# Rebalancing the Mamba scan pipeline: which states ACT prepares, the depths of the da, hb and hc rings, the ACT schedule, and the Pool multiply by C

A Trainium2 kernel in raw Bass, reviewed for correctness before it was run.

## The reference

~~~python
import numpy as np
import jax
import jax.numpy as jnp
def _softmax(x, axis=-1):
    return jax.nn.softmax(x, axis=axis)
def _gelu(x):
    return jax.nn.gelu(x, approximate=True)
def _silu(x):
    return jax.nn.silu(x)
def _sigmoid(x):
    return jax.nn.sigmoid(x)
def _layernorm(x, axis=-1, eps=1e-05):
    m = jnp.mean(x, axis=axis, keepdims=True)
    v = jnp.var(x, axis=axis, keepdims=True)
    return (x - m) / jnp.sqrt(v + eps)
def _scatter_add(tgt, idx, src, axis=0):
    return tgt.at[idx].add(src)
def _segment_sum(src, seg, n):
    return jax.ops.segment_sum(src, seg, n)
kernel_name = 'mk_sandwich_d1_jaxref_r8_2f03ac'
def setup_inputs(seed: int=0):
    np.random.seed(seed)
    _w = jnp.asarray
    def _L0_attn_setup():
        import jax, jax.numpy as jnp
        import numpy as np
        D_MODEL = 128
        D_STATE = 16
        D_CONV = 4
        EXPAND = 2
        D_INNER = EXPAND * D_MODEL
        DT_RANK = (D_MODEL + 15) // 16
        BATCH = 2
        SEQ = 256
        EPS = 1e-05
        def _mamba_params(key, scale=0.02):
            ks = jax.random.split(key, 8)
            n = lambda k, s: jax.random.normal(k, s, jnp.float32) * scale
            return {'Win': n(ks[0], (2 * D_INNER, D_MODEL)), 'convw': n(ks[1], (D_INNER, 1, D_CONV)), 'convb': n(ks[2], (D_INNER,)), 'Wx': n(ks[3], (DT_RANK + 2 * D_STATE, D_INNER)), 'Wdt': n(ks[4], (D_INNER, DT_RANK)), 'bdt': n(ks[5], (D_INNER,)), 'Alog': jnp.log(jnp.tile(jnp.arange(1, D_STATE + 1, dtype=jnp.float32), (D_INNER, 1))), 'D': jnp.ones((D_INNER,), jnp.float32), 'Wout': n(ks[6], (D_MODEL, D_INNER))}
        def _mamba(x, Win, convw, convb, Wx, Wdt, bdt, Alog, Dp, Wout):
            B, L, _ = x.shape
            xz = jnp.einsum('bld,ed->ble', x, Win)
            u, z = jnp.split(xz, 2, axis=-1)
            uc = jnp.transpose(u, (0, 2, 1))
            uc = jnp.pad(uc, ((0, 0), (0, 0), (D_CONV - 1, 0)))
            uc = jax.lax.conv_general_dilated(uc, convw, (1,), 'VALID', feature_group_count=D_INNER)
            uc = uc + convb[None, :, None]
            u = jax.nn.silu(jnp.transpose(uc, (0, 2, 1)))
            xdbl = jnp.einsum('bld,ed->ble', u, Wx)
            dtr, Bm, Cm = jnp.split(xdbl, [DT_RANK, DT_RANK + D_STATE], axis=-1)
            dt = jax.nn.softplus(jnp.einsum('blr,dr->bld', dtr, Wdt) + bdt)
            A = -jnp.exp(Alog)
            def step(h, ins):
                dt_t, u_t, B_t, C_t = ins
                h = jnp.exp(dt_t[..., None] * A) * h + (dt_t * u_t)[..., None] * B_t[:, None, :]
                y_t = jnp.einsum('bdn,bn->bd', h, C_t)
                return (h, y_t)
            h0 = jnp.zeros((B, D_INNER, D_STATE), jnp.float32)
            xs = (jnp.moveaxis(dt, 1, 0), jnp.moveaxis(u, 1, 0), jnp.moveaxis(Bm, 1, 0), jnp.moveaxis(Cm, 1, 0))
            _, ys = jax.lax.scan(step, h0, xs)
            y = jnp.moveaxis(ys, 0, 1) + u * Dp
            y = y * jax.nn.silu(z)
            return jnp.einsum('bld,ed->ble', y, Wout)
        key = jax.random.key(seed)
        kx, kf, kb = jax.random.split(key, 3)
        inp = {'x': jax.random.normal(kx, (BATCH, SEQ, D_MODEL), jnp.float32), 'norm_g': jnp.ones((D_MODEL,), jnp.float32), 'norm_b': jnp.zeros((D_MODEL,), jnp.float32)}
        for pfx, k in (('f', kf), ('b', kb)):
            for name, v in _mamba_params(k).items():
                inp[f'{pfx}_{name}'] = v
        return inp
    _L0_attn_in = _L0_attn_setup()
    def _L0_ffn_setup():
        import jax, jax.numpy as jnp
        import numpy as np
        HID = 128
        NH = 16
        NKV = 4
        HD = HID // NH
        E = 8
        TOPK = 2
        FFN = 256
        EPS = 1e-05
        THETA = 10000.0
        def _rmsnorm(x, w):
            var = jnp.mean(x * x, axis=-1, keepdims=True)
            return x * jax.lax.rsqrt(var + EPS) * w
        def _rope_tables(S):
            inv_freq = 1.0 / THETA ** (jnp.arange(0, HD, 2, dtype=jnp.float32) / HD)
            freqs = jnp.arange(S, dtype=jnp.float32)[:, None] * inv_freq[None, :]
            emb = jnp.concatenate([freqs, freqs], axis=-1)
            return (jnp.cos(emb), jnp.sin(emb))
        def _apply_rope(t, cos, sin):
            t1, t2 = jnp.split(t, 2, axis=-1)
            rot = jnp.concatenate([-t2, t1], axis=-1)
            return t * cos[None, :, None, :] + rot * sin[None, :, None, :]
        key = jax.random.key(seed)
        ks = jax.random.split(key, 6)
        B, S = (1, 256)
        x = jax.random.normal(ks[0], (B, S, HID), dtype=jnp.float32)
        wqkv = jax.random.normal(ks[1], ((NH + 2 * NKV) * HD, HID), dtype=jnp.float32) * 0.02
        wo = jax.random.normal(ks[2], (HID, NH * HD), dtype=jnp.float32) * 0.02
        gate_w = jax.random.normal(ks[3], (E, HID), dtype=jnp.float32) * 0.02
        w13 = jax.random.normal(ks[4], (E, 2 * FFN, HID), dtype=jnp.float32) * 0.02
        w2 = jax.random.normal(ks[5], (E, HID, FFN), dtype=jnp.float32) * 0.02
        return {'x': x, 'ln1_w': jnp.ones((HID,), jnp.float32), 'ln2_w': jnp.ones((HID,), jnp.float32), 'wqkv': wqkv, 'wo': wo, 'gate_w': gate_w, 'w13': w13, 'w2': w2}
    _L0_ffn_in = _L0_ffn_setup()
    _d = {'L0_attn_x': _L0_attn_in['x'], 'L0_attn_norm_g': _L0_attn_in['norm_g'], 'L0_attn_norm_b': _L0_attn_in['norm_b'], 'L0_attn_f_Win': _L0_attn_in['f_Win'], 'L0_attn_f_convw': _L0_attn_in['f_convw'], 'L0_attn_f_convb': _L0_attn_in['f_convb'], 'L0_attn_f_Wx': _L0_attn_in['f_Wx'], 'L0_attn_f_Wdt': _L0_attn_in['f_Wdt'], 'L0_attn_f_bdt': _L0_attn_in['f_bdt'], 'L0_attn_f_Alog': _L0_attn_in['f_Alog'], 'L0_attn_f_D': _L0_attn_in['f_D'], 'L0_attn_f_Wout': _L0_attn_in['f_Wout'], 'L0_attn_b_Win': _L0_attn_in['b_Win'], 'L0_attn_b_convw': _L0_attn_in['b_convw'], 'L0_attn_b_convb': _L0_attn_in['b_convb'], 'L0_attn_b_Wx': _L0_attn_in['b_Wx'], 'L0_attn_b_Wdt': _L0_attn_in['b_Wdt'], 'L0_attn_b_bdt': _L0_attn_in['b_bdt'], 'L0_attn_b_Alog': _L0_attn_in['b_Alog'], 'L0_attn_b_D': _L0_attn_in['b_D'], 'L0_attn_b_Wout': _L0_attn_in['b_Wout'], 'L0_ffn_ln1_w': _L0_ffn_in['ln1_w'], 'L0_ffn_ln2_w': _L0_ffn_in['ln2_w'], 'L0_ffn_wqkv': _L0_ffn_in['wqkv'], 'L0_ffn_wo': _L0_ffn_in['wo'], 'L0_ffn_gate_w': _L0_ffn_in['gate_w'], 'L0_ffn_w13': _L0_ffn_in['w13'], 'L0_ffn_w2': _L0_ffn_in['w2']}
    _x0 = _d['L0_attn_x']
    _d['L0_attn_x'] = jax.random.normal(jax.random.fold_in(jax.random.key(seed), 1), (8, 512, 128), dtype=_x0.dtype)
    del _x0
    return _d
def reference(L0_attn_x, L0_attn_norm_g, L0_attn_norm_b, L0_attn_f_Win, L0_attn_f_convw, L0_attn_f_convb, L0_attn_f_Wx, L0_attn_f_Wdt, L0_attn_f_bdt, L0_attn_f_Alog, L0_attn_f_D, L0_attn_f_Wout, L0_attn_b_Win, L0_attn_b_convw, L0_attn_b_convb, L0_attn_b_Wx, L0_attn_b_Wdt, L0_attn_b_bdt, L0_attn_b_Alog, L0_attn_b_D, L0_attn_b_Wout, L0_ffn_ln1_w, L0_ffn_ln2_w, L0_ffn_wqkv, L0_ffn_wo, L0_ffn_gate_w, L0_ffn_w13, L0_ffn_w2):
    def _L0_attn_ref(x, norm_g, norm_b, f_Win, f_convw, f_convb, f_Wx, f_Wdt, f_bdt, f_Alog, f_D, f_Wout, b_Win, b_convw, b_convb, b_Wx, b_Wdt, b_bdt, b_Alog, b_D, b_Wout):
        import jax, jax.numpy as jnp
        import numpy as np
        D_MODEL = 128
        D_STATE = 16
        D_CONV = 4
        EXPAND = 2
        D_INNER = EXPAND * D_MODEL
        DT_RANK = (D_MODEL + 15) // 16
        BATCH = 2
        SEQ = 256
        EPS = 1e-05
        def _mamba_params(key, scale=0.02):
            ks = jax.random.split(key, 8)
            n = lambda k, s: jax.random.normal(k, s, jnp.float32) * scale
            return {'Win': n(ks[0], (2 * D_INNER, D_MODEL)), 'convw': n(ks[1], (D_INNER, 1, D_CONV)), 'convb': n(ks[2], (D_INNER,)), 'Wx': n(ks[3], (DT_RANK + 2 * D_STATE, D_INNER)), 'Wdt': n(ks[4], (D_INNER, DT_RANK)), 'bdt': n(ks[5], (D_INNER,)), 'Alog': jnp.log(jnp.tile(jnp.arange(1, D_STATE + 1, dtype=jnp.float32), (D_INNER, 1))), 'D': jnp.ones((D_INNER,), jnp.float32), 'Wout': n(ks[6], (D_MODEL, D_INNER))}
        def _mamba(x, Win, convw, convb, Wx, Wdt, bdt, Alog, Dp, Wout):
            B, L, _ = x.shape
            xz = jnp.einsum('bld,ed->ble', x, Win)
            u, z = jnp.split(xz, 2, axis=-1)
            uc = jnp.transpose(u, (0, 2, 1))
            uc = jnp.pad(uc, ((0, 0), (0, 0), (D_CONV - 1, 0)))
            uc = jax.lax.conv_general_dilated(uc, convw, (1,), 'VALID', feature_group_count=D_INNER)
            uc = uc + convb[None, :, None]
            u = jax.nn.silu(jnp.transpose(uc, (0, 2, 1)))
            xdbl = jnp.einsum('bld,ed->ble', u, Wx)
            dtr, Bm, Cm = jnp.split(xdbl, [DT_RANK, DT_RANK + D_STATE], axis=-1)
            dt = jax.nn.softplus(jnp.einsum('blr,dr->bld', dtr, Wdt) + bdt)
            A = -jnp.exp(Alog)
            def step(h, ins):
                dt_t, u_t, B_t, C_t = ins
                h = jnp.exp(dt_t[..., None] * A) * h + (dt_t * u_t)[..., None] * B_t[:, None, :]
                y_t = jnp.einsum('bdn,bn->bd', h, C_t)
                return (h, y_t)
            h0 = jnp.zeros((B, D_INNER, D_STATE), jnp.float32)
            xs = (jnp.moveaxis(dt, 1, 0), jnp.moveaxis(u, 1, 0), jnp.moveaxis(Bm, 1, 0), jnp.moveaxis(Cm, 1, 0))
            _, ys = jax.lax.scan(step, h0, xs)
            y = jnp.moveaxis(ys, 0, 1) + u * Dp
            y = y * jax.nn.silu(z)
            return jnp.einsum('bld,ed->ble', y, Wout)
        mu = jnp.mean(x, axis=-1, keepdims=True)
        var = jnp.var(x, axis=-1, keepdims=True)
        xn = (x - mu) * jax.lax.rsqrt(var + EPS) * norm_g + norm_b
        y_fwd = _mamba(xn, f_Win, f_convw, f_convb, f_Wx, f_Wdt, f_bdt, f_Alog, f_D, f_Wout)
        y_bwd = _mamba(jnp.flip(xn, axis=1), b_Win, b_convw, b_convb, b_Wx, b_Wdt, b_bdt, b_Alog, b_D, b_Wout)
        y_bwd = jnp.flip(y_bwd, axis=1)
        return x + y_fwd + y_bwd
    def _L0_ffn_ref(x, ln1_w, ln2_w, wqkv, wo, gate_w, w13, w2):
        import jax, jax.numpy as jnp
        import numpy as np
        HID = 128
        NH = 16
        NKV = 4
        HD = HID // NH
        E = 8
        TOPK = 2
        FFN = 256
        EPS = 1e-05
        THETA = 10000.0
        def _rmsnorm(x, w):
            var = jnp.mean(x * x, axis=-1, keepdims=True)
            return x * jax.lax.rsqrt(var + EPS) * w
        def _rope_tables(S):
            inv_freq = 1.0 / THETA ** (jnp.arange(0, HD, 2, dtype=jnp.float32) / HD)
            freqs = jnp.arange(S, dtype=jnp.float32)[:, None] * inv_freq[None, :]
            emb = jnp.concatenate([freqs, freqs], axis=-1)
            return (jnp.cos(emb), jnp.sin(emb))
        def _apply_rope(t, cos, sin):
            t1, t2 = jnp.split(t, 2, axis=-1)
            rot = jnp.concatenate([-t2, t1], axis=-1)
            return t * cos[None, :, None, :] + rot * sin[None, :, None, :]
        B, S, _ = x.shape
        h = _rmsnorm(x, ln1_w)
        qkv = jnp.einsum('bsh,oh->bso', h, wqkv)
        q = qkv[..., :NH * HD].reshape(B, S, NH, HD)
        k = qkv[..., NH * HD:(NH + NKV) * HD].reshape(B, S, NKV, HD)
        v = qkv[..., (NH + NKV) * HD:].reshape(B, S, NKV, HD)
        cos, sin = _rope_tables(S)
        q = _apply_rope(q, cos, sin)
        k = _apply_rope(k, cos, sin)
        groups = NH // NKV
        k = jnp.repeat(k, groups, axis=2)
        v = jnp.repeat(v, groups, axis=2)
        scale = HD ** (-0.5)
        scores = jnp.einsum('bqhd,bkhd->bhqk', q, k) * scale
        causal = jnp.tril(jnp.ones((S, S), dtype=bool))
        scores = jnp.where(causal[None, None], scores, jnp.finfo(scores.dtype).min)
        probs = jax.nn.softmax(scores, axis=-1)
        attn = jnp.einsum('bhqk,bkhd->bqhd', probs, v).reshape(B, S, NH * HD)
        x = x + jnp.einsum('bso,ho->bsh', attn, wo)
        h = _rmsnorm(x, ln2_w).reshape(-1, HID)
        T = h.shape[0]
        logits = jnp.einsum('th,eh->te', h, gate_w)
        rprobs = jax.nn.softmax(logits.astype(jnp.float32), axis=-1)
        topw, topi = jax.lax.top_k(rprobs, TOPK)
        topw = topw / jnp.sum(topw, axis=-1, keepdims=True)
        wfull = jnp.zeros((T, E), jnp.float32).at[jnp.arange(T)[:, None], topi].set(topw)
        wfull = wfull.astype(h.dtype)
        out = jnp.zeros((T, HID), h.dtype)
        for e in range(E):
            w1 = w13[e, :FFN]
            w3 = w13[e, FFN:]
            g = jax.nn.silu(h @ w1.T) * (h @ w3.T)
            out = out + jnp.einsum('tf,hf->th', g, w2[e]) * wfull[:, e:e + 1]
        return x + out.reshape(B, S, HID)
    x = L0_attn_x
    x = x + _layernorm(_L0_attn_ref(_layernorm(x, axis=-1), L0_attn_norm_g, L0_attn_norm_b, L0_attn_f_Win, L0_attn_f_convw, L0_attn_f_convb, L0_attn_f_Wx, L0_attn_f_Wdt, L0_attn_f_bdt, L0_attn_f_Alog, L0_attn_f_D, L0_attn_f_Wout, L0_attn_b_Win, L0_attn_b_convw, L0_attn_b_convb, L0_attn_b_Wx, L0_attn_b_Wdt, L0_attn_b_bdt, L0_attn_b_Alog, L0_attn_b_D, L0_attn_b_Wout), axis=-1)
    x = x + _layernorm(_L0_ffn_ref(_layernorm(x, axis=-1), L0_ffn_ln1_w, L0_ffn_ln2_w, L0_ffn_wqkv, L0_ffn_wo, L0_ffn_gate_w, L0_ffn_w13, L0_ffn_w2), axis=-1)
    return x
_drawn_inputs = setup_inputs
def setup_inputs(seed=0):
    import zlib
    import numpy as np
    out = dict(_drawn_inputs(seed))
    spreads = {'L0_attn_norm_g': (1.0, 0.6),
     'L0_attn_norm_b': (0.0, 0.8),
     'L0_attn_f_D': (1.0, 0.6),
     'L0_attn_b_D': (1.0, 0.6),
     'L0_ffn_ln1_w': (1.0, 0.6),
     'L0_ffn_ln2_w': (1.0, 0.6)}
    factors = {'L0_attn_f_Win': 8.0,
     'L0_attn_f_convw': 8.0,
     'L0_attn_f_convb': 8.0,
     'L0_attn_f_Wx': 8.0,
     'L0_attn_f_Wdt': 8.0,
     'L0_attn_f_bdt': 8.0,
     'L0_attn_f_Alog': 8.0,
     'L0_attn_f_Wout': 8.0,
     'L0_attn_b_Win': 8.0,
     'L0_attn_b_convw': 8.0,
     'L0_attn_b_convb': 8.0,
     'L0_attn_b_Wx': 8.0,
     'L0_attn_b_Wdt': 8.0,
     'L0_attn_b_bdt': 8.0,
     'L0_attn_b_Alog': 8.0,
     'L0_attn_b_Wout': 8.0,
     'L0_ffn_wqkv': 8.0,
     'L0_ffn_wo': 8.0,
     'L0_ffn_gate_w': 8.0,
     'L0_ffn_w13': 8.0,
     'L0_ffn_w2': 8.0}
    for name, (base, spread) in spreads.items():
        noise = np.random.default_rng([zlib.crc32(name.encode()), seed]).standard_normal(out[name].shape)
        drawn = base * np.exp(spread * noise) if base else spread * noise
        out[name] = jnp.asarray(drawn.astype(out[name].dtype))
    for name, factor in factors.items():
        out[name] = (out[name] * factor).astype(out[name].dtype)
    return out
~~~

## The kernel before

This version passed the check below.

Parts that the change does not touch are left out, as marked.

~~~python
from contextlib import ExitStack
import numpy as np
import concourse.bass as bass
from concourse import mybir
ALU = mybir.AluOpType
ACT = mybir.ActivationFunctionType
F32 = mybir.dt.float32
BF16 = mybir.dt.bfloat16
F16 = mybir.dt.float16
P = 128
NB = 8
SEQ = 512
DM = 128
TC = SEQ // P
DI = 256
NH2 = DI // P
NS = 16
NTAP = 4
DTR = 8
NDIR = 2
STEPS = NS * NH2
EPS = 1e-5
C_FIRST = 4
LAG_Y = 5
SPLIT_ROWS = 3 * 32
DT_ROW = 96
class Counts:
    def __init__(self):
        self.per, self.ahead = {}, {}
    def add(self, sem, per, credited):
        self.per[sem.name], self.ahead[sem.name] = per, per if credited else 0
    def __call__(self, sem, b, c):
        per, ahead = self.per[sem.name], self.ahead[sem.name]
        assert c >= 1 or (ahead and c > -per), (sem.name, c)
        value = b * per + c + ahead
        assert not isinstance(value, int) or value > 0, (sem.name, b, c)
        return value
    def in_register(self, eng, sem, b, c):
        value = self(sem, b, c)
        return value if isinstance(value, int) else eng.to_reg(value)
def is_first(b):
    return isinstance(b, int) and b == 0
BY_ACT = (3, 5, 7, 9, 11)
BY_DVE = tuple(n for n in range(NS) if n not in BY_ACT)
NA, ND = len(BY_ACT), len(BY_DVE)
NGROUP = 4
PER_GROUP = NS // NGROUP
LAG_N = 2
def mamba_phase(nc, sems, x, x1, cscr, w):
    with ExitStack() as ctx:
        def sb(name, shape, dt=F32):
            return ctx.enter_context(nc.sbuf_tensor(name, shape, dt))
        def pb(name, shape):
            return ctx.enter_context(nc.psum_tensor(name, shape, F32))
        count = Counts()
        credited = {e: [] for e in ("sync", "tensor", "scalar", "vector", "gpsimd")}
        def sig(name, per, producer=None):
            s = sems.enter_context(nc.semaphore(name))
            count.add(s, per, producer is not None)
            if producer is not None:
                credited[producer].append((s, per))
            return s
        ident = sb("ident", [P, P])
        win_u = sb("win_u", [P, NDIR, DI])
        win_z = sb("win_z", [P, NDIR, DI])
        wu = sb("wu", [P, NDIR, NTAP, DI])
        wx = sb("wx", [P, NDIR, NH2, P])
        wdt = sb("wdt", [P, NDIR, DI])
        wout = sb("wout", [P, NDIR, NH2, DM])
        col = sb("col", [P, NDIR, NH2, 3])
        a_neg = sb("a_neg", [P, NDIR, NH2, NS])
        ncol = sb("ncol", [P, 2])
        sel = sb("sel", [SPLIT_ROWS, NS, P], BF16)
        mhalf = sb("mhalf", [P, 2, TC])
        eps = sb("eps", [P, TC])
        xin = sb("xin", [P, TC, DM])
        xln = sb("xln", [P, TC, DM])
        xres = sb("xres", [P, 2, TC, DM])
        xn = sb("xn", [P, TC, DM])
        stats = sb("stats", [P, 2, TC, 6])
        mv = sb("mv", [P, 2, TC, 2])
        rstd = sb("rstd", [P, 2, TC])
        ln_var = sb("ln_var", [P, 2, TC])
        ln_r = sb("ln_r", [P, 2, TC])
        xpad = sb("xpad", [P, NDIR, NTAP - 1 + SEQ])
        u = sb("u", [P, NH2, SEQ])
        sz = sb("sz", [P, NDIR, TC, DI])
        xd = sb("xd", [P, SEQ])
        st = sb("st", [SPLIT_ROWS, NDIR, SEQ], BF16)
        rem = sb("rem", [SPLIT_ROWS, SEQ])
        mid2 = sb("mid2", [32, SEQ], BF16)
        t_abs = sb("t_abs", [P, SEQ])
        t_ln = sb("t_ln", [P, NH2, SEQ])
        t_relu = sb("t_relu", [P, NH2, SEQ])
        dt = sb("dt", [P, NDIR, NH2, SEQ])
        dtu = sb("dtu", [P, NDIR, NH2, SEQ])
        diag_d = sb("diag_d", [P, NDIR, NH2, P])
        dtut = sb("dtut", [P, NDIR, TC, DI])
        bt = sb("bt", [P, NDIR, TC, NS])
        cb = sb("cb", [P, NS, SEQ])
        yg = sb("yg", [P, TC, DI])
        ygt = sb("ygt", [P, NDIR, NH2, SEQ])
        res = sb("res", [P, TC, DM])
        x1t = sb("x1t", [P, TC, DM])
        NDA, NHB, NHC, NTB = 4, 4, 4, 3
        da = sb("da", [P, NDA, NH2, SEQ])
        hb = sb("hb", [P, NHB, NH2 * SEQ])
        hc = sb("hc", [P, NHC, NH2, SEQ])
        dbut = sb("dbut", [P, NTB, TC, DI])
        sel32 = dbut[0:SPLIT_ROWS, 0:2].rearrange("r a c n -> r (a c n)").rearrange("r (n p) -> r n p", p=P)
        dbu = pb("dbu", [P, 2, NH2, SEQ])
        yp = pb("yp", [P, TC, DI])
        wp = pb("wp", [P, 2, SEQ])
        weights_loaded = sems.enter_context(nc.semaphore("weights_loaded"))
        taps_folded = sems.enter_context(nc.semaphore("taps_folded"))
        sel_cast = sems.enter_context(nc.semaphore("sel_cast"))
        a_ready = sems.enter_context(nc.semaphore("a_ready"))
        consts_set = sems.enter_context(nc.semaphore("consts_set"))
        da_zeroed = sems.enter_context(nc.semaphore("da_zeroed"))
        diag_set = sems.enter_context(nc.semaphore("diag_set"))
        x_loaded = sig("x_loaded", 16)
        x_kept = sig("x_kept", 32, "sync")
        c_written = sig("c_written", 32, "sync")
        c_group = [sig(f"c_group{g}", 32, "sync") for g in range(NGROUP)]
        x1_stored = sig("x1_stored", 16, "sync")
        xt_ready = sig("xt_ready", 1, "tensor")
        u_ready = sig("u_ready", 4)
        z_ready = sig("z_ready", 4, "tensor")
        xd_ready = sig("xd_ready", 2, "tensor")
        dtp_ready = sig("dtp_ready", 4, "tensor")
        b_ready = sig("b_ready", NDIR * NS, "tensor")
        bt_ready = sig("bt_ready", 2, "tensor")
        dtut_ready = sig("dtut_ready", 2, "tensor")
        y_added = sig("y_added", NDIR * (NS + 1), "tensor")
        ygt_ready = sig("ygt_ready", 4, "tensor")
        out_ready = sig("out_ready", 1, "tensor")
        xpad_done = sig("xpad_done", 2)
        silu_done = sig("silu_done", 8)
# ... lines 139 to 156 left out
        rem_done = sig("rem_done", 2, "gpsimd")
        hc_done = sig("hc_done", NDIR * NS, "gpsimd")
        block = ctx.enter_context(nc.Block())
        weights = ((ident, "ident"), (win_u, "win_u"), (win_z, "win_z"), (wu, "tap_w"), (wx, "wx"),
# ... lines 161 to 182 left out
        def sp_c_load(sp, b, d, g):
            written = count.in_register(sp, c_written, b, 16 * d + 16)
            used = count.in_register(sp, hc_done, b, NS * (d - 1) + PER_GROUP * (g + 1))
            sp.wait_ge(c_written, written)
            sp.wait_ge(hc_done, used)
            n0, n1 = PER_GROUP * g, PER_GROUP * (g + 1)
            sp.dma_start(cb[:, n0:n1], cscr[d:d + 1, n0:n1].to_broadcast([P, PER_GROUP, SEQ])
                         ).then_inc(c_group[g], 16)
        def sp_store(sp, b):
# ... lines 192 to 268 left out
        def pe_fill(pe, b, d, n):
# ... lines 270 to 276 left out
            else:
                pe.wait_ge(dbut_done, count(dbut_done, b, NA * d + BY_ACT.index(n) + 1))
                for h in range(NH2):
                    for c in range(TC):
                        last = nc.tensor.transpose(dbu[:, n % 2, h, c * P:(c + 1) * P],
                                                   dbut[:, BY_ACT.index(n) % NTB, c, h * P:(h + 1) * P], ident[:, :])
            last.then_inc(b_ready, 1)
        def pe_bt(pe, b, d):
# ... lines 285 to 290 left out
        def pe_dtut(pe, b, d):
# ... lines 292 to 294 left out
            for c in range(TC):
                for h in range(NH2):
                    at = c % 2 * DI + h * P
                    last = nc.tensor.transpose(wp[:, c // 2, at:at + P], dtu[:, d, h, c * P:(c + 1) * P], ident[:, :])
            last.then_inc(dtut_ready, 1)
        def pe_y(pe, b, d, n):
# ... lines 301 to 308 left out
            else:
                pe.wait_ge(hc_done, count(hc_done, b, NS * d + n + 1))
                for h in range(NH2):
                    for c in range(TC):
                        last = nc.tensor.matmul(yp[:, c, h * P:(h + 1) * P], hc[:, n % NHC, h, c * P:(c + 1) * P],
                                                ident[:, :], is_transpose=True, start=False, stop=(n == NS - 1),
                                                skip_group_check=True)
# ... lines 316 to 425 left out
        def act_xd(act, b, d, k):
# ... lines 427 to 439 left out
            else:
                nc.scalar.activation(mid2[:, :], rem[0:32, :], ACT.Copy).then_inc(xd_done, 1)
        def act_soft(act, b, d, h, k):
            n = 8 * d + 4 * h
            bias = col[:, d, h, 1:2]
# ... lines 445 to 460 left out
            act.wait_ge(dbut_done, count(dbut_done, b, NA * (d - 1)))
            nc.scalar.activation(bt[:, d], wp[:, 1 - d, 0:TC * NS].rearrange("p (c r) -> p c r", c=TC),
                                 ACT.Copy).then_inc(bt_done, 1)
        def act_dtut(act, b, d):
            act.wait_ge(dtut_ready, count(dtut_ready, b, d + 1))
            act.wait_ge(dbut_done, count(dbut_done, b, NA * (d - 1)))
            nc.scalar.activation(dtut[:, d].rearrange("p c n -> p (c n)"), wp[:, :, :].rearrange("p k n -> p (k n)"),
                                 ACT.Copy).then_inc(dtut_done, 1)
        def act_dbut(act, b, d, n):
            k = BY_ACT.index(n)
            if k == 0:
                act.wait_ge(dtut_done, count(dtut_done, b, d + 1))
            slot_before = BY_ACT[k - NTB] + (NS * d if k >= NTB else NS * (d - 1))
            act.wait_ge(b_ready, count(b_ready, b, slot_before + 1))
            for c in range(TC):
                last = nc.scalar.activation(dbut[:, k % NTB, c, :], dtut[:, d, c, :], ACT.Copy,
                                            scale=bt[:, d, c, n:n + 1])
            last.then_inc(dbut_done, 1)
        def act_da(act, b, d, s):
            n, h = s // 2, s % 2
            if s == 0:
                act.wait_ge(dt_done, count(dt_done, b, 2 * d + 1))
            if h == 0:
                act.wait_ge(scan_done, count(scan_done, b, NS * d + n + 1 - NDA))
            nc.scalar.activation(da[:, n % NDA, h, 1:], dt[:, d, h, 1:], ACT.Exp,
                                 scale=a_neg[:, d, h, n:n + 1]).then_inc(da_done, 1)
        def act_ygt(act, b, d, h):
            act.wait_ge(ygt_ready, count(ygt_ready, b, 2 * d + h + 1))
            if h == 0:
                act.wait_ge(out_ready, count(out_ready, b, 0))
            out = ygt[:, d, h, :]
            nc.scalar.activation(out[:, ::-1] if d else out, wp[:, h, :], ACT.Copy).then_inc(ygt_done, 1)
        def act_front(act, b, d, at):
            if at == 17 and d == 0:
                act_xpad(act, b, 0)
                act_xpad(act, b, 1)
            if at == 23:
                act_silu_u(act, b, d, 0)
                act_silu_u(act, b, d, 1)
                act_silu_z(act, b, d, 0)
                act_silu_z(act, b, d, 1)
                act.preload_act_table_set("natural_log_exp_and_others")
            if at == 24:
                act_xd(act, b, d, 0)
                act_xd(act, b, d, 1)
                act_bt(act, b, d)
            if at == 26:
                act_xd(act, b, d, 2)
                act_xd(act, b, d, 3)
            if at in (27, 28):
                for k in range(4):
                    act_soft(act, b, d, at - 27, k)
        def act_unit(act, b, d, front=None, tail=None):
            for s in range(STEPS):
                act_da(act, b, d, s)
                if s == 5:
                    act_dtut(act, b, d)
                if s % 2 == 1 and s // 2 + 1 in BY_ACT:
                    act_dbut(act, b, d, s // 2 + 1)
                if tail and s in (16, 17):
                    act_ygt(act, *tail, s - 16)
                if front:
                    act_front(act, *front, s)
        @block.scalar
        def _(act):
            for s, per in credited["scalar"]:
                act.sem_inc(s, per)
            act.preload_act_table_set("natural_log_exp_and_others")
            act.wait_ge(weights_loaded, n_weights)
            nc.scalar.activation(a_neg[...], a_neg[...], ACT.Exp).then_inc(a_ready, 1)
            act.wait_ge(a_ready, 1)
            nc.scalar.activation(a_neg[...], a_neg[...], ACT.Copy, scale=-1.0).then_inc(a_ready, 1)
            nc.scalar.activation(sel[:, :, :], sel32, ACT.Copy).then_inc(sel_cast, 1)
            for d in range(NDIR):
                for h in range(NH2):
                    nc.scalar.activation(diag_d[:, d, h, :], ident[:, :], ACT.Copy,
                                         scale=col[:, d, h, 2:3]).then_inc(diag_set, 1)
            for at in range(STEPS):
                act_front(act, 0, 0, at)
            act.wait_ge(a_ready, 2)
            act.wait_ge(sel_cast, 1)
            act_unit(act, 0, 0, front=(0, 1))
            with act.Fori(0, NB - 1) as b:
                act_unit(act, b, 1, front=(b + 1, 0), tail=(b, 0))
                act_unit(act, b + 1, 0, front=(b + 1, 1), tail=(b, 1))
            act_unit(act, NB - 1, 1, tail=(NB - 1, 0))
            act_ygt(act, NB - 1, 1, 0)
            act_ygt(act, NB - 1, 1, 1)
        def dve_ln(dve, b, k):
            if k == 0:
                dve.wait_ge(x_loaded, count(x_loaded, b, 16))
                dve.wait_ge(ln_step, count(ln_step, b, 0))
            if k == 2:
                dve.wait_ge(rstd_done, count(rstd_done, b, 3))
# ... lines 555 to 557 left out
            for c in range(TC):
# ... lines 559 to 562 left out
                else:
                    dst = (xln, xn)[k - 2]
                    i = nc.vector.tensor_scalar(dst[:, c, :], xin[:, c, :], mv[:, 0, c, 0:1],
                                                ln_r[:, k - 2, c:c + 1], ALU.subtract, ALU.mult)
                i.then_inc(ln_step, 1)
        def dve_ln_stats_wait(dve, b):
            dve.wait_ge(ln_step, count(ln_step, b, 4))
        def dve_dt(dve, b, d, k):
# ... lines 571 to 574 left out
            else:
                dve.wait_ge(dt_done, count(dt_done, b, 2 * d + 1))
                dve.wait_ge(dbu_done, count(dbu_done, b, ND * (d - 1)))
                nc.vector.tensor_tensor(dtu[:, d], dt[:, d], u[:, :, :], ALU.mult).then_inc(dt_done, 1)
        def dve_dbu(dve, b, d, n):
            if n == 0:
                dve.wait_ge(dt_done, count(dt_done, b, 2 * d + 2))
            dve.wait_ge(b_ready, count(b_ready, b, NS * d + n + 1))
            nc.vector.tensor_tensor(dbu[:, n % 2], dtu[:, d], dbu[:, n % 2], ALU.mult).then_inc(dbu_done, 1)
        def dve_scan(dve, b, d, n):
            if n in BY_DVE:
# ... lines 586 to 588 left out
            dve.wait_ge(da_done, count(da_done, b, STEPS * d + 2 * n + 2))
            dve.wait_ge(hc_done, count(hc_done, b, NS * d + n + 1 - NHB))
            nc.vector.tensor_tensor_scan(hb[:, n % NHB, :], da[:, n % NDA].rearrange("p h t -> p (h t)"),
                                         dbu[:, n % 2].rearrange("p h t -> p (h t)"), 0.0,
                                         ALU.mult, ALU.add).then_inc(scan_done, 1)
        def dve_yg(dve, b, d):
            dve.wait_ge(y_added, count(y_added, b, y_count(d, NS - 1)))
            dve.wait_ge(silu_done, count(silu_done, b, 4 * d + 4))
            dve.wait_ge(ygt_ready, count(ygt_ready, b, 2 * d))
            nc.vector.tensor_tensor(yg[:, :, :], yp[:, :, :], sz[:, d], ALU.mult).then_inc(yg_done, 1)
        def dve_end(dve, b, k):
            if k == 0:
# ... lines 601 to 605 left out
            else:
# ... lines 607 to 611 left out
                for c in range(TC):
# ... lines 613 to 616 left out
                    else:
                        i = nc.vector.tensor_scalar(x1t[:, c, :], res[:, c, :], mv[:, 1, c, 0:1],
                                                    rstd[:, 1, c:c + 1], ALU.subtract, ALU.mult)
                    i.then_inc(end_step, 1)
        def dve_unit(dve, b, d, front=None, tail=None):
# ... lines 622 to 639 left out
        def _(dve):
# ... lines 641 to 648 left out
            for d in range(NDIR):
                nc.vector.tensor_tensor(wu[:, d], win_u[:, d:d + 1, :].to_broadcast([P, NTAP, DI]), wu[:, d],
                                        ALU.mult).then_inc(taps_folded, 1)
            dve_dt(dve, 0, 0, 0)
            dve_dt(dve, 0, 0, 1)
# ... lines 654 to 659 left out
            dve_yg(dve, NB - 1, 1)
            for k in range(4):
                if k == 2:
                    dve.wait_ge(end_step, count(end_step, NB - 1, 4))
                dve_end(dve, NB - 1, k)
        def pool_ln_rstd(pool, b):
            pool.wait_ge(ln_step, count(ln_step, b, 8))
            nc.gpsimd.tensor_tensor(ln_var[:, 0, :], mv[:, 0, :, 1], eps[:, :], ALU.add).then_inc(rstd_done, 1)
            nc.gpsimd.tensor_scalar(ln_var[:, 1, :], mv[:, 0, :, 1], 1.0 + EPS, EPS * EPS,
                                    ALU.mult, ALU.add).then_inc(rstd_done, 1)
            pool.wait_ge(rstd_done, count(rstd_done, b, 2))
            nc.gpsimd.tensor_tensor(ln_r[:, :, :], ln_var[:, :, :], mhalf[:, :, :], ALU.pow).then_inc(rstd_done, 1)
        def pool_end_rstd(pool, b):
            pool.wait_ge(end_step, count(end_step, b, 8))
            nc.gpsimd.tensor_tensor(rstd[:, 0, :], mv[:, 1, :, 1], eps[:, :], ALU.add).then_inc(end_rstd, 1)
            pool.wait_ge(end_rstd, count(end_rstd, b, 1))
            nc.gpsimd.tensor_tensor(rstd[:, 1, :], rstd[:, 0, :], mhalf[:, 0, :], ALU.pow).then_inc(end_rstd, 1)
        def pool_rem(pool, b, d):
            pool.wait_ge(xd_done, count(xd_done, b, 4 * d + 2))
            pool.wait_ge(part_done, count(part_done, b, d))
            nc.gpsimd.tensor_tensor(rem[:, :], xd[0:SPLIT_ROWS, :], st[:, d, :],
                                    ALU.subtract).then_inc(rem_done, 1)
        def pool_part(pool, b, d):
            pool.wait_ge(xd_done, count(xd_done, b, 4 * d + 4))
            nc.gpsimd.tensor_tensor(st[0:32, d, :], rem[0:32, :], mid2[:, :], ALU.subtract).then_inc(part_done, 1)
        def pool_x1(pool, b):
            pool.wait_ge(end_step, count(end_step, b, 12))
            nc.gpsimd.tensor_tensor(x1t[:, :, :], x1t[:, :, :], xres[:, 0], ALU.add).then_inc(x1_done, 1)
        def pool_hc(pool, b, d, n):
            if n % PER_GROUP == 0:
                pool.wait_ge(c_group[n // PER_GROUP], count(c_group[n // PER_GROUP], b, 16 * d + 16))
            pool.wait_ge(scan_done, count(scan_done, b, NS * d + n + 1))
            pool.wait_ge(y_added, count(y_added, b, y_count(d, n - NHC) - (n < NHC)))
            nc.gpsimd.tensor_tensor(hc[:, n % NHC], hb[:, n % NHB, :].rearrange("p (h t) -> p h t", h=NH2),
                                    cb[:, n, :].unsqueeze(1).to_broadcast([P, NH2, SEQ]), ALU.mult).then_inc(hc_done, 1)
        def pool_unit(pool, b, d, front=None, tail=None):
            for n in range(NS):
                if front and front[1] == 0 and n == 1:
                    pool_ln_rstd(pool, front[0])
                if tail and tail[1] == 1 and n == 12:
                    pool_end_rstd(pool, tail[0])
                if tail and tail[1] == 1 and n == 14:
                    pool_x1(pool, tail[0])
                if front and n == 12:
                    pool_rem(pool, *front)
                if front and n == 13:
                    pool_part(pool, *front)
                pool_hc(pool, b, d, n)
        @block.gpsimd
        def _(pool):
            for s, per in credited["gpsimd"]:
                pool.sem_inc(s, per)
            nc.gpsimd.memset(mhalf[:, :, :], -0.5).then_inc(consts_set, 1)
            nc.gpsimd.memset(eps[:, :], EPS).then_inc(consts_set, 1)
            nc.gpsimd.memset(xpad[:, :, 0:NTAP - 1], 0.0).then_inc(consts_set, 1)
            pool.wait_ge(consts_set, 3)
            pool_ln_rstd(pool, 0)
            pool_rem(pool, 0, 0)
            pool_part(pool, 0, 0)
            pool_unit(pool, 0, 0, front=(0, 1))
            with pool.Fori(0, NB - 1) as b:
                pool_unit(pool, b, 1, front=(b + 1, 0), tail=(b, 0))
                pool_unit(pool, b + 1, 0, front=(b + 1, 1), tail=(b, 1))
            pool_unit(pool, NB - 1, 1, tail=(NB - 1, 0))
            pool_end_rstd(pool, NB - 1)
            pool_x1(pool, NB - 1)
NHEAD, NKV, HD = 16, 4, 8
GH = NHEAD // NKV
NE, FF = 8, 256
NF = FF // P
PART_ROWS = 9 * HD
QK_ROWS = PART_ROWS + 3
SCALE = HD ** -0.5
PAIRS = NHEAD // 2
PAIR_TILES = (((0, 0, 0),), ((0, 1, 0), (0, 3, 384)), ((0, 2, 0), (1, 2, 256)), ((1, 0, 0),), ((1, 1, 0), (1, 3, 384)))
NPT = len(PAIR_TILES)
ST_TILES = PAIRS * NPT
GROUP_TILES = ST_TILES // NKV
LAG = 4
LIFT = 3.9
MAX_TILES = [(c, h, n) for g in range(NKV) for c, n in ((0, 4), (1, 2), (2, 1), (3, 1))
             for h in range(GH * g, GH * (g + 1), n)]
MT = len(MAX_TILES)
SLOTS = 5 * NE
EARLY_SLOTS = 7
MAIN_END = 24
MAIN_SLOTS = {2 * (k - EARLY_SLOTS) + 4: k for k in range(EARLY_SLOTS, MAIN_END)}
TURN_SLOTS = {(k - MAIN_END) * 34 // (SLOTS - MAIN_END): k for k in range(MAIN_END, SLOTS)}
def ffn_phase(nc, sems, x1, out, qscr, kscr, w):
    with ExitStack() as ctx:
        def sb(name, shape, dt=F32):
            return ctx.enter_context(nc.sbuf_tensor(name, shape, dt))
        def pb(name, shape):
            return ctx.enter_context(nc.psum_tensor(name, shape, F32))
        count = Counts()
        credited = {e: [] for e in ("sync", "tensor", "scalar", "vector", "gpsimd")}
        def sig(name, per, producer=None):
            s = sems.enter_context(nc.semaphore(name))
# ... lines 758 to 805 left out
        NPR = 6
# ... lines 807 to 844 left out
        rest_loaded = sems.enter_context(nc.semaphore("weights2_rest_loaded"))
        loaded = sems.enter_context(nc.semaphore("weights2_loaded"))
        consts = sems.enter_context(nc.semaphore("consts2_set"))
        casts = sems.enter_context(nc.semaphore("casts2_done"))
# ... lines 849 to 932 left out
        def sp_parts_in(sp, b):
            sp.wait_ge(qk_written, count(qk_written, b, 96))
            for g0, g1, done in ((0, NKV - 1, qk_loaded), (NKV - 1, NKV, qk_last)):
                sp.wait_ge(st_ready, count(st_ready, b, GROUP_TILES * g1 - ST_TILES))
                h0_, h1 = GH * g0, GH * g1
                for a in range(3):
                    sp.dma_start(q9[a * 3 * HD:(a + 1) * 3 * HD, h0_:h1].rearrange("r h s -> r (h s)"),
                                 qscr[a:a + 1, :, h0_:h1].rearrange("a d h s -> a d (h s)")
                                 .to_broadcast([3, HD, (h1 - h0_) * SEQ])).then_inc(done, 16)
                sp.dma_start(k9[0:PART_ROWS, g0:g1].rearrange("r h s -> r (h s)"),
                             kscr[:, :, g0:g1].rearrange("b d h s -> b d (h s)").rearrange("b d n -> (b d) n")
                             .unsqueeze(0).to_broadcast([3, 3 * HD, (g1 - g0) * SEQ])).then_inc(done, 16)
        def sp_max(sp, b):
            scores_before = count.in_register(sp, st_ready, b, 0)
# ... lines 947 to 1013 left out
        def pe_max(pe, b, t):
# ... lines 1015 to 1023 left out
            for i in range(n):
                at = i * width
                nc.tensor.matmul(sp_[:, t % 2, at + c * P:at + width], identb[:, :], mask[:, 0, :],
                                 start=(i == 0), stop=False, skip_group_check=True)
                last = nc.tensor.matmul(sp_[:, t % 2, at:at + width],
                                        q9[0:PART_ROWS, h0_ + i, c * P:(c + 1) * P],
                                        k9[0:PART_ROWS, (h0_ + i) // 4, 0:width],
# ... lines 1031 to 1039 left out
        def pieces(t):
            i, j = t // NPT, t % NPT
            return [(2 * i + hh, kc, at) for hh, kc, at in PAIR_TILES[j]]
        def pe_st(pe, b, t):
            if t == 0:
                pe.wait_ge(m_loaded, count(m_loaded, b, 48))
                pe.wait_ge(max_done, count(max_done, b, MT))
            if t >= 2:
                pe.wait_ge(exp_done, count(exp_done, b, t - 1))
            for i, (h, kc, at) in enumerate(pieces(t)):
                nc.tensor.matmul(sp_[:, t % 2, at:at + P], identb[:, :], mask[:, 1, :],
                                 start=(i == 0), stop=False, skip_group_check=True)
                last = nc.tensor.matmul(sp_[:, t % 2, at:at + SEQ - kc * P],
                                        k9[:, h // 4, kc * P:(kc + 1) * P], q9[:, h, kc * P:],
                                        start=False, stop=True, skip_group_check=True)
            last.then_inc(st_ready, 1)
        def pe_pv(pe, b, t):
# ... lines 1057 to 1063 left out
            ps = pieces(t)
            for i, (h, kc, at) in enumerate(ps):
                for part in range(2):
                    first = t % GROUP_TILES == 0 and part == 0
                    final = t % GROUP_TILES == GROUP_TILES - 1 and i == len(ps) - 1 and part == 1
                    last = nc.tensor.matmul(og[:, kc * P:], vpad[:, kc, h, :],
                                            pp[:, t % NPR, part, at:at + SEQ - kc * P],
                                            start=first, stop=final, skip_group_check=True)
            last.then_inc(pv_done, 1)
# ... lines 1073 to 1223 left out
        def act_vpad(act, b):
# ... lines 1225 to 1227 left out
            for part in range(3):
                v_all = vb[:, part].rearrange("p c g d -> p (c g) d").unsqueeze(2).to_broadcast([P, TC * NKV, GH, HD])
                nc.scalar.activation(vpad_diag(32 * part), v_all, ACT.Copy).then_inc(vpad_done, 1)
        def act_den(act, b, group):
# ... lines 1232 to 1398 left out
        def dve_in_norm(dst, which):
            for c in range(TC):
                nc.vector.tensor_scalar(dst[:, c, :], xa[:, c, :], mv[:, 0, c, 0:1], ln_r[:, which, c:c + 1],
                                        ALU.subtract, ALU.mult).then_inc(in_step, 1)
        def dve_in(dve, b, k):
            s = in_step
# ... lines 1405 to 1417 left out
        def dve_rope(dve, b, k):
# ... lines 1419 to 1423 left out
            if k < 2:
                nc.vector.tensor_tensor(rot[:, k, :], m0[:, :], trig[:, k, :], ALU.mult).then_inc(rope_mul, 1)
            else:
                at = 32 * (k - 2)
                nc.vector.tensor_tensor(rotk[:, k - 2, :], m0[at:at + 32, :], trig[0:32, k - 2, :],
                                        ALU.mult).then_inc(rope_mul, 1)
        def dve_max(dve, b, t):
            c, h, n = MAX_TILES[t]
# ... lines 1432 to 1437 left out
        def dve_nm(dve, b):
            dve.wait_ge(nm_act, count(nm_act, b, 1))
            dve.wait_ge(nm_rem, count(nm_rem, b, 0))
            nc.vector.scalar_tensor_tensor(nmr[:, :], og[0:NHEAD, :], -1.0, nm[:, 0, :],
                                           ALU.mult, ALU.subtract).then_inc(nm_rem, 1)
            dve.wait_ge(nm_act, count(nm_act, b, 2))
            dve.wait_ge(m_loaded, count(m_loaded, b, 0))
# ... lines 1445 to 1451 left out
        def dve_og_fin(dve, b, c):
# ... lines 1453 to 1457 left out
            dve.wait_ge(og_fin, count(og_fin, b, 2 * c + 1))
            nc.vector.tensor_tensor(ot[:, cols], osum[:, cols], rec[:, cols], ALU.mult).then_inc(og_fin, 1)
        def dve_post(dve, b, k):
            if k == 0:
# ... lines 1462 to 1472 left out
        def over(a, axis):
            return a[:, :, :].unsqueeze(axis).to_broadcast([P, TC, NE, NE])
        def dve_gate(dve, b, k):
            s = gate_step
# ... lines 1477 to 1485 left out
            if k == 2:
                i = v.tensor_tensor(ex[:, :, :], lg[:, :, :], lmax[:, :].unsqueeze(2).to_broadcast([P, TC, NE]),
                                    ALU.subtract)
            if k == 3:
# ... lines 1490 to 1492 left out
            if k == 5:
                i = v.tensor_tensor(eqm[:, :, :, :], eqm[:, :, :, :],
                                    tri[:, :, :].unsqueeze(1).to_broadcast([P, TC, NE, NE]), ALU.mult)
            if k == 6:
                i = v.tensor_tensor(gtm[:, :, :, :], gtm[:, :, :, :], eqm[:, :, :, :], ALU.add)
            if k == 7:
                i = v.reduce_sum(rank[:, :, :], gtm[:, :, :, :], mybir.AxisListType.X)
            if k == 8:
                dve.wait_ge(ex_done, count(ex_done, b, 1))
                i = v.scalar_tensor_tensor(rank[:, :, :], rank[:, :, :], 1.5, ex[:, :, :], ALU.is_lt, ALU.mult)
            if k == 9:
                i = v.reduce_sum(wsum[:, 0, :], rank[:, :, :], mybir.AxisListType.X)
# ... lines 1505 to 1521 left out
        def dve_h2e(dve, b, e):
            dve.wait_ge(wbc_ready, count(wbc_ready, b, e + 1))
            dve.wait_ge(b_ready, count(b_ready, b, NF * (e - 1)))
            nc.vector.tensor_tensor(h2e[:, e % 2, :], h2t[:, :], m1[:, :], ALU.mult).then_inc(h2e_done, 1)
        def dve_ga(dve, b, n):
            dve.wait_ge(th_done, count(th_done, b, n + 1))
            dve.wait_ge(g_done, count(g_done, b, n - 1))
            nc.vector.scalar_tensor_tensor(ga[:, n % 2, :], th[:, n % 2, :], 1.0, pa[:, :],
                                           ALU.add, ALU.mult).then_inc(ga_done, 1)
        def dve_g(dve, b, n):
            dve.wait_ge(b_ready, count(b_ready, b, n + 1))
            dve.wait_ge(ga_done, count(ga_done, b, n + 1))
            dve.wait_ge(down_done, count(down_done, b, n - 1))
            nc.vector.scalar_tensor_tensor(g[:, n % 2, :], ga[:, n % 2, :], 0.5, pbk[:, :],
                                           ALU.mult, ALU.mult).then_inc(g_done, 1)
        def dve_end(dve, b, k):
            if k == 0:
# ... lines 1539 to 1611 left out
        def _(dve):
# ... lines 1613 to 1632 left out
            dve_turn(dve, end=NB - 1)
        def pool_rstd(pool, b, side, done, at, steps, after):
            pool.wait_ge(steps, count(steps, b, after))
            nc.gpsimd.tensor_tensor(rt[:, side, 2, :], mv[:, side, :, 1], eps[:, :], ALU.add).then_inc(done, 1)
            pool.wait_ge(done, count(done, b, at + 1))
            nc.gpsimd.tensor_tensor(rt[:, side, 3, :], rt[:, side, 2, :], mhalf[:, 0, :], ALU.pow).then_inc(done, 1)
        def pool_in_rstd(pool, b):
            pool.wait_ge(in_step, count(in_step, b, 8))
            nc.gpsimd.tensor_tensor(ln_var[:, 0, :], mv[:, 0, :, 1], eps[:, :], ALU.add).then_inc(in_rstd, 1)
            nc.gpsimd.tensor_scalar(ln_var[:, 1, :], mv[:, 0, :, 1], 1.0 + EPS, EPS * EPS,
                                    ALU.mult, ALU.add).then_inc(in_rstd, 1)
            pool.wait_ge(in_rstd, count(in_rstd, b, 2))
            nc.gpsimd.tensor_tensor(ln_r[:, :, :], ln_var[:, :, :], mhalf[:, :, :], ALU.pow).then_inc(in_rstd, 1)
        def pool_rms(pool, b, side, done, at, steps, after):
            pool.wait_ge(steps, count(steps, b, after))
            nc.gpsimd.tensor_tensor(rt[:, side, 0, :], mv[:, side, :, 0], mv[:, side, :, 0],
                                    ALU.mult).then_inc(done, 1)
            pool.wait_ge(done, count(done, b, at + 1))
            nc.gpsimd.tensor_tensor(rt[:, side, 1, :], rt[:, side, 0, :], mv[:, side, :, 1],
                                    ALU.add).then_inc(done, 1)
            pool.wait_ge(done, count(done, b, at + 2))
            nc.gpsimd.tensor_tensor(rt[:, side, 2, :], rt[:, side, 1, :], eps[:, :], ALU.add).then_inc(done, 1)
            pool.wait_ge(done, count(done, b, at + 3))
            nc.gpsimd.tensor_tensor(rt[:, side, 3, :], rt[:, side, 2, :], mhalf[:, 0, :], ALU.pow).then_inc(done, 1)
        def pool_add(pool, b, k):
# ... lines 1658 to 1673 left out
        def pool_h2n(pool, b):
            pool.wait_ge(post_rstd, count(post_rstd, b, 4))
            pool.wait_ge(x2t_ready, count(x2t_ready, b, 0))
            r = rt[:, 1, 3, :].unsqueeze(2).to_broadcast([P, TC, DM])
            nc.gpsimd.tensor_tensor(h2n[:, :, :], x2[:, :, :], r, ALU.mult).then_inc(h2n_done, 1)
        def pool_out(pool, b):
            mean = mv[:, 2, :, 0:1].to_broadcast([P, TC, DM])
# ... lines 1681 to 1684 left out
            pool.wait_ge(out_done, count(out_done, b, 1))
            nc.gpsimd.tensor_tensor(yo[:, :, :], yo[:, :, :], r, ALU.mult).then_inc(out_done, 1)
            pool.wait_ge(out_done, count(out_done, b, 2))
            pool.wait_ge(xr_loaded, count(xr_loaded, b, 16))
# ... lines 1689 to 1786 left out
def lay_out_ffn(v):
# ... lines 1788 to 1802 left out
    return {
        "ident": np.eye(P, dtype=np.float32),
        "mask": np.stack([causal, causal.T], 1),
        "trig": np.stack([np.tile(np.cos(angle).T, (NHEAD, 1)),
                          np.tile(np.sin(angle).T * sign[:, None], (NHEAD, 1))], 1).astype(np.float32),
# ... lines 1808 to 1818 left out
def kernel(**inputs):
# ... lines 1820 to 1823 left out
    def given(prefix, parts):
        aps = {}
        for name, a in parts.items():
            arrays[prefix + name] = np.ascontiguousarray(a)
            aps[name] = nc.dram_tensor(prefix + name, a.shape, F32, kind="ExternalInput").ap()
# ... lines 1829 to 1832 left out
    out = nc.dram_tensor("out", (NB, SEQ, DM), F32, kind="ExternalOutput").ap()
    scratch = {
        "x1": nc.dram_tensor("x1_scratch", (NB, SEQ, DM), F32, kind="Internal").ap(),
        "c": nc.dram_tensor("c_scratch", (NDIR, NS, SEQ), F32, kind="Internal").ap(),
        "q": nc.dram_tensor("q_scratch", (3, HD, NHEAD, SEQ), BF16, kind="Internal").ap(),
        "k": nc.dram_tensor("k_scratch", (3, HD, NKV, SEQ), BF16, kind="Internal").ap(),
# ... lines 1839 to 1843 left out
~~~

## The change

The change lets the scalar engine run further ahead of the scan. The decay ring `da` grows to seven slots, paid for by cutting the state ring `hb` and the product ring `hc` to three each. ACT now prepares four states per unit instead of five, and its front and tail work moves to later steps to match the longer lead. The Pool product of state and C is issued as one plain instruction per half, with one completion increment after the second.

~~~diff
--- before.py
+++ after.py
@@ -39,9 +39,9 @@
         value = self(sem, b, c)
         return value if isinstance(value, int) else eng.to_reg(value)
 def is_first(b):
     return isinstance(b, int) and b == 0
-BY_ACT = (3, 5, 7, 9, 11)
+BY_ACT = (4, 7, 10, 13)
 BY_DVE = tuple(n for n in range(NS) if n not in BY_ACT)
 NA, ND = len(BY_ACT), len(BY_DVE)
 NGROUP = 4
 PER_GROUP = NS // NGROUP
@@ -101,9 +101,9 @@
         yg = sb("yg", [P, TC, DI])
         ygt = sb("ygt", [P, NDIR, NH2, SEQ])
         res = sb("res", [P, TC, DM])
         x1t = sb("x1t", [P, TC, DM])
-        NDA, NHB, NHC, NTB = 4, 4, 4, 3
+        NDA, NHB, NHC, NTB = 7, 3, 3, 3
         da = sb("da", [P, NDA, NH2, SEQ])
         hb = sb("hb", [P, NHB, NH2 * SEQ])
         hc = sb("hc", [P, NHC, NH2, SEQ])
         dbut = sb("dbut", [P, NTB, TC, DI])
@@ -490,36 +490,34 @@
                 act.wait_ge(out_ready, count(out_ready, b, 0))
             out = ygt[:, d, h, :]
             nc.scalar.activation(out[:, ::-1] if d else out, wp[:, h, :], ACT.Copy).then_inc(ygt_done, 1)
         def act_front(act, b, d, at):
-            if at == 17 and d == 0:
+            if at == 25 and d == 0:
                 act_xpad(act, b, 0)
                 act_xpad(act, b, 1)
-            if at == 23:
+            if at == 31:
                 act_silu_u(act, b, d, 0)
                 act_silu_u(act, b, d, 1)
                 act_silu_z(act, b, d, 0)
                 act_silu_z(act, b, d, 1)
                 act.preload_act_table_set("natural_log_exp_and_others")
-            if at == 24:
                 act_xd(act, b, d, 0)
                 act_xd(act, b, d, 1)
                 act_bt(act, b, d)
-            if at == 26:
                 act_xd(act, b, d, 2)
                 act_xd(act, b, d, 3)
-            if at in (27, 28):
-                for k in range(4):
-                    act_soft(act, b, d, at - 27, k)
+                for h in range(NH2):
+                    for k in range(4):
+                        act_soft(act, b, d, h, k)
         def act_unit(act, b, d, front=None, tail=None):
             for s in range(STEPS):
                 act_da(act, b, d, s)
                 if s == 5:
                     act_dtut(act, b, d)
                 if s % 2 == 1 and s // 2 + 1 in BY_ACT:
                     act_dbut(act, b, d, s // 2 + 1)
-                if tail and s in (16, 17):
-                    act_ygt(act, *tail, s - 16)
+                if tail and s in (22, 23):
+                    act_ygt(act, *tail, s - 22)
                 if front:
                     act_front(act, *front, s)
         @block.scalar
         def _(act):
@@ -689,10 +687,12 @@
             if n % PER_GROUP == 0:
                 pool.wait_ge(c_group[n // PER_GROUP], count(c_group[n // PER_GROUP], b, 16 * d + 16))
             pool.wait_ge(scan_done, count(scan_done, b, NS * d + n + 1))
             pool.wait_ge(y_added, count(y_added, b, y_count(d, n - NHC) - (n < NHC)))
-            nc.gpsimd.tensor_tensor(hc[:, n % NHC], hb[:, n % NHB, :].rearrange("p (h t) -> p h t", h=NH2),
-                                    cb[:, n, :].unsqueeze(1).to_broadcast([P, NH2, SEQ]), ALU.mult).then_inc(hc_done, 1)
+            for h in range(NH2):
+                last = nc.gpsimd.tensor_tensor(hc[:, n % NHC, h], hb[:, n % NHB, h * SEQ:(h + 1) * SEQ],
+                                               cb[:, n, :], ALU.mult)
+            last.then_inc(hc_done, 1)
         def pool_unit(pool, b, d, front=None, tail=None):
             for n in range(NS):
                 if front and front[1] == 0 and n == 1:
                     pool_ln_rstd(pool, front[0])
~~~

## The check

The check is the build for the chip, then a run in the instruction-level simulator with its race detector on. The run must end, and the outputs must be finite and agree with the reference within bounds. The ways it can end:

A. it passes
B. a data race: two accesses to the same memory (SBUF, PSUM or DRAM) that nothing orders, a PSUM bank conflict among them
C. a semaphore race: a wait that different increments can meet, or an increment or clear that is not ordered with a wait and can change what the wait sees
D. deadlock or hang: instructions wait on each other for ever, whether the build finds the cycle, the simulator stops, or the run times out
E. NaN or inf turns up in an output or on the way
F. wrong values: finite, but they differ from the reference by more than the check allows
G. a read of memory that was never written or still holds another tile's data, or an access out of bounds
H. the build refuses the kernel: no space, an operand or instruction that the hardware rules do not allow, or a check of the builder such as low-precision accumulation
I. the chip stops the program with an error

## The review, before the run

**SBUF space.** Adding up the Mamba tensors gives about 209,632 bytes per partition, against 205,536 before. The Trainium skill's SBUF page leaves about 208 KiB (212,992) usable, so the set fits with roughly 3 KiB to spare.

**Pool split.** The two `tensor_tensor` calls write disjoint halves and neither reads the other's output. The increment sits on the second, so there is still one per n and `hc_done` keeps its 32 per batch. Safe.

**ACT schedule.** `act_da` at n waits for `n + 1 - NDA` scans.
- The tail at s=22 (n=11, depth 7) needs 5 scans, exactly what s=16 needed at depth 4.
- `act_xpad` goes from 5 to 6 scans, silu from 8 to 9. `act_xd` and `act_soft` needed 9 to 11 and now need 9.
- All `act_dbut` calls precede the s=31 block. A cycle with the hidden PE order is possible but unlikely.

**PE lag.** Taking `LAG_N = 2` as y(n) following fill(n+3): that fill needs scan(n+1), which needs hc(n-2), which needs y(n-5). The chain only runs backwards, so it does not deadlock.

**Ring indices across units (least trust).** Slots are `n % NHB`, `n % NHC` and `n % NDA`, and n restarts at 0 in every unit of 16. The waits assume that the slot's previous user is n minus the depth. That holds at a boundary only if the depth divides 16. Four did; three and seven do not.

- `hb`: state 15 uses slot 15 % 3 = 0, and state 0 of the next unit uses slot 0 again. The scan waits on `count(hc_done, b, NS * d + n + 1 - NHB)`, which is NS*d - 2. That covers hc(0..13), while hc(15) still reads slot 0. The other visible waits on this path, `da_done`, `b_ready` and `dt_done`, do not follow hc(15). DVE may write `hb[:, 0]` while Pool reads it.
- `hc`: hc(0) of the next unit writes slot 0, last filled by hc(15). Its wait, `y_count(d, n - NHC) - (n < NHC)`, resolves to y(13) of the previous unit. hc(0) needs only scan(0) and y(13), so Pool can overwrite the slot before PE's transposes read it. `c_group` does not order this either, since `sp_c_load` waits on `c_written` and `hc_done`.
- `da`: slots 0 and 1 were last used by states 14 and 15. State 0 waits for NS*d - 6 scans (through state 9) and state 1 for NS*d - 5 (through state 10). The `dt_done` wait at s=0 might cover this if DVE's `dve_dt` comes after scan(15), but that code is not shown.

States 1 and 2 in the three-slot rings are safe: their previous users are 13 and 14, and their waits cover 14 and 15. The boundary error recurs at every unit, first at (0,0) to (0,1).

**`dbut`.** With four states in three slots, slot 0 was last used by state 13, but `BY_ACT[k - NTB]` names state 7. The old list had a similar mismatch. It was hidden because `da` at depth 4 had already waited for scan 14 by then. At depth 7, da(3) waits only through scan 12, so safety rests on other waits, such as those behind `pe_dtut`.

**Numerics and layout.** Shapes, dtypes and broadcasts of the split multiply match. The first unit gives right values. If the races were not reported, the last state's contribution would be corrupted into wrong finite values.

The `hb` and `hc` conflicts at n=0 are unordered accesses that the race detector should report as soon as the second unit begins.

Chances: A 3%, B 85%, C 1%, D 4%, E 1%, F 4%, G 1%, H 1%, I 0%.

Forecast: B

## The result

The version failed with a data race.

~~~text
RaceCondition: Single-core race (core 0)
READ(da) without proper synchronization with prior op WRITE(da) which is Activation instruction #95, but this READ is only synchronized with Activation instructions through #92.
Prior Instruction I-1842 : ACT Activation wait:S[scan_done]>=R[Activation_tmp_1839] out=[dt.float32@da_set+1025:[[7168, 128], [1, 511]]] in=[dt.float32@dt_set+1025:[[2048, 128], [1, 511]], 0, dt.float32@a_neg_set+33:[[64, 128], [1, 1]], 0] func=ActivationFunctionType.Exp  update:S[da_done]++1
Current Instruction I-2460 : DVE TensorScalarPtr wait:S[hc_done]>=45 out=[dt.float32@hb_set:[[3072, 128], [1, 1024]]] in=[dt.float32@da_set+1024:[[7168, 128], [1, 1024]], 0, dt.float32@dbu_set+1024:[[2048, 128], [1, 1024]]] op0=AluOpType.mult reverse0=False op1=AluOpType.add reverse1=False apply_transpose=False is_tensor_scalar_addr=False is_scalar_tensor_tensor=True is_tensor_tensor_scan=True negate_second_output=False  update:S[scan_done]++1
~~~

## The repair

A later version passed the same check. Against the failing version:

~~~diff
--- before.py
+++ after.py
@@ -96,19 +96,19 @@
         dtu = sb("dtu", [P, NDIR, NH2, SEQ])
         diag_d = sb("diag_d", [P, NDIR, NH2, P])
         dtut = sb("dtut", [P, NDIR, TC, DI])
         bt = sb("bt", [P, NDIR, TC, NS])
         cb = sb("cb", [P, NS, SEQ])
         yg = sb("yg", [P, TC, DI])
         ygt = sb("ygt", [P, NDIR, NH2, SEQ])
         res = sb("res", [P, TC, DM])
         x1t = sb("x1t", [P, TC, DM])
-        NDA, NHB, NHC, NTB = 7, 3, 3, 3
+        NDA, NHB, NHC, NTB = 8, 4, 2, 2
         da = sb("da", [P, NDA, NH2, SEQ])
         hb = sb("hb", [P, NHB, NH2 * SEQ])
         hc = sb("hc", [P, NHC, NH2, SEQ])
         dbut = sb("dbut", [P, NTB, TC, DI])
         sel32 = dbut[0:SPLIT_ROWS, 0:2].rearrange("r a c n -> r (a c n)").rearrange("r (n p) -> r n p", p=P)
         dbu = pb("dbu", [P, 2, NH2, SEQ])
         yp = pb("yp", [P, TC, DI])
         wp = pb("wp", [P, 2, SEQ])
         weights_loaded = sems.enter_context(nc.semaphore("weights_loaded"))
~~~

## Why

The ring index restarts at 0 in every unit of 16 states, and `act_da` waits as if the ring ran on without a break:

`act.wait_ge(scan_done, count(scan_done, b, NS * d + n + 1 - NDA))`

For a state n < `NDA`, this waits for the scan of state n + 16 - `NDA` of the unit before. That state used the same slot only if `NDA` divides 16. The change set `NDA, NHB, NHC, NTB = 7, 3, 3, 3`, and 7 does not divide 16.

**The read.** It takes `da_set+1024` (slot 1), `dbu_set+1024` (odd n) and writes `hb_set` (slot 0). Of 0 to 15, only n = 15 gives 15 % 7 = 1 and 15 % 3 = 0 with n odd. Its wait `S[hc_done]>=45` is the credit of 32 plus 15 + 1 - 3 = 13, so it is the scan of state 15 in unit (0, 0).

**The write.** It starts at `da_set+1025`: slot 1, first half. Counting Activation instructions, with one per visible semaphore increment in the bodies left out:
- 7 in the preamble and 19 for front (0, 0);
- 49 in unit (0, 0): 32 decays, one `act_dtut`, and 16 in `act_dbut`;
- 17 for front (0, 1).

That makes 92. Numbers 93 and 94 are the two halves of state 0 of unit (0, 1), and 95 is the first half of its state 1.

Number 95 waits for 16 + 1 + 1 - 7 = 11 scans, which is through state 10. Slot 1 still held the decay of state 15, the sixteenth scan, and ACT overwrote it. In the reported order the write came before the read.

The `dt_done` wait at s = 0 did not help. The scan of state 15 is synchronised through 92, the last activation of front (0, 1). The last decay of unit (0, 0) is number 75, so the scan's own `da_done` wait cannot account for that. DVE therefore appears to run its `dve_dt` work for (0, 1) before that scan, which lets ACT go on.

**The repair.** It changes one line, to `NDA, NHB, NHC, NTB = 8, 4, 2, 2`. With `NDA = 8`, state 1 waits for 10 scans, and slot 1 was last used by state 9, the tenth. State 15 sits in slot 7, and state 7 of the next unit waits for all 16 scans. This cures the reported race. The `scan_done` wait in `act_da` and the `hc_done` wait in the scan each ask for one count less than in the failing version, since the rings they guard are one slot deeper; nothing is silenced.

The other three depths follow the same rule. At `NHB = 3` and `NHC = 3`, the waits at n = 0 fall short by the same arithmetic. At `NTB = 3` with four ACT states, k = 0 waits for state 7 while slot 0 was last filled for state 13. With 4, 2 and 2, each wait names the true previous user, if `y_count`, whose body is left out, resolves as the review took it. The four rings take 16 slots of 4 KiB per partition both before and after the repair.

`BY_ACT`, the moved ACT steps and the split Pool multiply stay as they are in the version that passed, so none of them is the fault in itself.

**Not settled.** The run stopped at the first report, so it shows nothing about `hb`, `hc` or `dbut`. Whether `NDA = 8` alone would pass is not run. The exact place of `dve_dt` among the DVE scans is inferred. That state 0, also short by the arithmetic, was not reported first suggests `dve_dt` stands between scans 14 and 15.

## On a chip

Yes, it can do harm: the Trainium skill's "Trainium Architecture — The Big Picture" says that engines run in parallel, synchronise only through semaphores, and that unsynchronised access to the same memory is a real hazard. If ACT arrives first, as in the reported order, the scan of state 15 uses the decay of state 1 of the next unit in its first half and gives wrong finite values with no error. No chip run is shown, and how often ACT would win there is unknown.

## The review in hindsight

The forecast and the cause were right. The step that decided it was "That holds at a boundary only if the depth divides 16. Four did; three and seven do not." The `da` bullet even gives the failing count, state 1 waiting "through state 10" while its slot belonged to state 15.

The ranking was off. The review expected "The `hb` and `hc` conflicts at n=0" to be reported "as soon as the second unit begins", but `da` came first, on the last scan of the first unit. Its doubt, "might cover this if DVE's `dve_dt` comes after scan(15)", concerned code that is left out, so leaving it open was fair.

One sentence does not fit its own list: "The first unit gives right values." The visible `scan_done` wait lets ACT overwrite slots 0 and 1 of `da` after 10 and 11 scans, so without that unproved `dt_done` cover the first unit's states 14 and 15 were already exposed.

## What to carry to other kernels

When a ring slot is chosen as n % depth and n restarts at each unit, a wait written as "current count minus depth" is right at the boundary only if the depth divides the number of uses per unit. After a change of a ring depth, list for the first few indices of the next unit who last used each slot and how far the wait really reaches. Do this for every ring the change touches, including one whose number of users changed while its depth did not, as with `dbut`. Another wait that happens to cover the gap at the old depth may stop covering it at the new one.
